# A change to a kernel

A Trainium2 kernel in Tile for eight cores. Each change is traced through the code before it is run; then its result is given, and at the end why.

## The inputs

From the reference program:

~~~python
kernel_name = 'mk_decoder_postln_d1_seqx_r8_4bc967'
~~~

The reference program's inputs, by name, type and shape, before any split over the cores:

~~~text
x: bfloat16 [32, 64, 512]
ctx_4096: bfloat16 [32, 64, 512]
L0_xattn_Wq: bfloat16 [512, 64]
L0_xattn_Wk: bfloat16 [512, 64]
L0_xattn_Wv: bfloat16 [512, 64]
L0_xattn_Wo: bfloat16 [64, 512]
L0_xattn_bo: bfloat16 [64]
L0_xattn_g: bfloat16 [1, 64, 1]
L0_ffn_w_gate: bfloat16 [1376, 512]
L0_ffn_w_up: bfloat16 [1376, 512]
L0_ffn_w_down: bfloat16 [512, 1376]
~~~

## The kernel

This version passes the check below. Parts that the changes do not touch are left out, as marked.

~~~python
# ... lines 1 to 5 stand in the diff
I16 = mybir.dt.int16
A = mybir.AluOpType
F = mybir.ActivationFunctionType
X = mybir.AxisListType
EIGHT = ("core_a", "core_b", "hbm")
GROUPS = [list(range(8))]
FFN, HID, NG = 1376, 512, 43
LIMIT = 128 * (32 + 2 * 512)
# ... lines 14 to 23 left out
class Plan:
    def __init__(self, banks, given=()):
        self.given, self.base = set(given), 0
        self.ops, self.last_w, self.readers, self.banks = [], {}, {}, banks
    def op(self, eng, dur, fn, r=(), w=(), lat=60, take=(), boost=0):
        i = len(self.ops)
        deps = set()
        for tok in r:
            if tok in self.last_w:
                deps.add(self.last_w[tok])
            else:
                assert tok in self.given, tok
        for tok in w:
            deps.update(self.readers.get(tok, ()))
            if tok in self.last_w:
                deps.add(self.last_w[tok])
        for tok in r:
            self.readers.setdefault(tok, []).append(i)
        for tok in w:
            self.last_w[tok] = i
            self.readers[tok] = []
        deps.discard(i)
        self.ops.append(dict(i=i, eng=eng, dur=dur, fn=fn, deps=deps, lat=lat, take=tuple(take), boost=boost + self.base, uses=set(r) | set(w)))
        return i
    def order(self):
        ops, n = self.ops, len(self.ops)
        succ = [[] for _ in ops]
        for o in ops:
            for d in o["deps"]:
                succ[d].append(o["i"])
        dist = [0.0] * n
        for i in reversed(range(n)):
            dist[i] = ops[i]["dur"] + ops[i]["lat"] + max((dist[k] for k in succ[i]), default=0.0)
        last_use = {}
        for o in ops:
            for tok in o["uses"]:
# ... lines 60 to 66 stand in the diff
        while ready_at:
            best = None
            for i, ra in ready_at.items():
                o = ops[i]
# ... lines 71 to 83 stand in the diff
            assert best is not None, "no bank is free"
            _, i, start = best
            o = ops[i]
            for k, ra in ready_at.items():
                p = ops[k]
                if p["eng"] == o["eng"] and not p["take"] and k != i:
                    st = max(ra, avail.get(p["eng"], 0.0))
# ... lines 91 to 104 stand in the diff
            done_at[i] = ends + o["lat"]
            for tok in o["uses"]:
# ... lines 107 to 113 stand in the diff
                if left[k] == 0:
                    ready_at[k] = max(done_at[d] for d in ops[k]["deps"])
        assert len(out) == n
        self.starts = {i: st for st, _, i in out}
        return [i for _, _, i in out]
    def emit(self):
        for i in self.order():
            self.ops[i]["fn"]()
class Direct:
    def op(self, eng, dur, fn, **kw):
        fn()
def dv(n, mode=1):
    return 70 + 1.042 * n / mode
def ac(n, aps=0):
    return 45 + 0.884 * n + 93 * aps
def kernel(tc, ins, outs):
    nc = tc.nc
# ... lines 131 to 137 stand in the diff
            if name not in tiles:
# ... lines 139 to 146 stand in the diff
        cx = T((128, 2, 512), BF, "cx")
        wqn = T((128, 4, 64), BF, "wqn")
        wkn = T((128, 4, 64), BF, "wkn")
        wvn = T((128, 4, 64), BF, "wvn")
        won = T((64, 512), BF, "won")
        bo2 = T((128, 1), BF, "bo2")
        g2 = T((128, 1), BF, "g2")
# ... lines 154 to 164 stand in the diff
        ld("xR", xR[:], x[:, :, :].rearrange("(s h) c l -> (h c) s l", h=2), lat=3500)
        wr = [ins["L0_ffn_w_gate"], ins["L0_ffn_w_up"]]
# ... lines 167 to 173 stand in the diff
        for i in range(2):
            ld("wgu%db" % i, wgu[0:48, i, 5], wr[i][640:688, :], lat=2500)
        ld("wvn", wvn[:], ins["L0_xattn_Wv"][:, :].rearrange("(j p) c -> p j c", p=128))
        ld("won", won[:], ins["L0_xattn_Wo"][:, :])
# ... lines 178 to 184 stand in the diff
        ident = T((128, 128), BF, "ident")
        ident2 = T((128, 128), BF, "ident2")
        bd = T((128, 16, 4, 32), BF, "bd")
        ones2 = T((128, 128), BF, "ones2")
# ... lines 189 to 193 left out
        negh = T((128, 1), F32, "negh")
        onef = T((128, 2), F32, "onef")
        wvo = T((65, 4, 2, 65), BF, "wvo")
        cT = T((128, 2, 4, 2, 65), BF, "cT")
# ... lines 198 to 204 stand in the diff
        P.op("POOL", 500, c_ident, w=["ident"], boost=90000)
        P.op("DVE", 100, lambda: v.tensor_scalar(out=ident2[:], in0=ident[:], scalar1=2.0, scalar2=None, op0=A.mult), r=["ident"], w=["ident2"])
        P.op("ACT", 1300, lambda: a.preload_act_table_set("natural_log_exp_and_others"), w=["table"], boost=80000)
        warm = T((128, 512), BF, "warm")
        P.op("DVE", 350, lambda: v.memset(warm[:].bitcast(F32), 0.0), w=["warm"], boost=90000)
        def c_warm():
            p_ = psum("pw")
            for _ in range(5):
                t.matmul(p_[:], warm[:, 0:128], warm[:], start=True, stop=True)
        P.op("PE", 2000, c_warm, r=["warm"], w=["pw"], take=["pw"], boost=90000)
        P.op("DVE", 1100, lambda: v.memset(bd[:].rearrange("p g l n -> p (g l n)").bitcast(F32), 0.0), w=["bd"], boost=80000)
        def c_small():
            g.memset(zb[:], 16 * 0.34657359027997264 + 2.0794415416798357)
            g.memset(epsb[:], 1e-5)
            g.memset(negh[:], -0.5)
# ... lines 220 to 222 left out
            for bh in range(2):
                for j in range(4):
                    for h2 in range(2):
                        c0 = 64 * (1 - bh)
                        g.memset(indd[64 * h2:64 * h2 + 64, bh, j, c0:c0 + 64].rearrange("p (r h) -> p r h", h=8)[:, :, 2 * j + h2], 1.0)
# ... lines 228 to 232 left out
        P.op("POOL", 2500, c_small, w=["small"], boost=30000)
        def c_zero():
            g.memset(WkT[64:128, 0, :], 0.0)
            g.memset(WkT[0:64, 1, :], 0.0)
        P.op("POOL", 1000, c_zero, w=["WkT0"], boost=60000)
        def c_zero2():
            g.memset(cT[:, :, :, :, 64:65], 1.0)
            g.memset(wvo[:], 0.0)
            g.memset(wvo[64:65, :, :, 64:65], 1.0)
        P.op("POOL", 700, c_zero2, w=["cT0", "wvo"], boost=30000)
        def c_zero3():
# ... lines 244 to 253 stand in the diff
        pe = T((128, 2, 32, 8), BF, "pe")
        pn = T((128, 2, 32, 8), BF, "pn")
        pt = T((128, 16, 32), BF, "pt")
        mx, sm = T((128, 16), F32, "mx"), T((128, 16), F32, "sm")
# ... lines 258 to 261 left out
        for hf in range(2):
            def s1_scores(hf=hf):
                psum("sc%d" % hf)
# ... lines 265 to 268 left out
            P.op("PE", 1050, s1_scores, r=["xT"], w=["sc%d" % hf], take=["sc%d" % hf], boost=B1)
        P.op("DVE", 1130, lambda: v.tensor_copy(out=xTl[:, 0:32, :], in_=xT[:, :, 0:32].rearrange("c b l -> c l b")), r=["xT"], w=["xTl0"], boost=B1 + 20000)
        P.op("POOL", 1130, lambda: g.tensor_copy(out=xTl[:, 32:64, :], in_=xT[:, :, 32:64].rearrange("c b l -> c l b")), r=["xT"], w=["xTl1"], boost=B1)
        def s1_xt():
            xtp = psum("xtp", (128, 16, 64), BF)
            for gi in range(16):
                t.transpose(xtp[:, gi, :], xTl[:, 4 * gi:4 * gi + 4, :].rearrange("c l b -> c (l b)"), ident[0:64, 0:64])
        P.op("PE", 900, s1_xt, r=["xTl0", "xTl1", "ident"], w=["xtp"], take=["xtp"], boost=B1 - 10000)
        P.op("ACT", 950, lambda: a.copy(out=XT[:], in_=bank["xtp"][:]), r=["xtp", "table"], w=["XT"], boost=50000)
        for hf in range(2):
            h_ = str(hf)
            gs_ = slice(8 * hf, 8 * hf + 8)
            P.op("DVE", dv(256), lambda hf=hf, gs_=gs_: v.tensor_reduce(out=mx[:, gs_], in_=scv(hf), axis=X.X, op=A.max), r=["sc" + h_], w=["mx" + h_], boost=B1)
            P.op("DVE", dv(256), lambda hf=hf, gs_=gs_: v.tensor_tensor(out=sd[:, gs_], in0=scv(hf), in1=mx[:, gs_].unsqueeze(2).to_broadcast([128, 8, 32]), op=A.subtract), r=["sc" + h_, "mx" + h_], w=["sd" + h_], boost=B1)
            P.op("ACT", ac(256), lambda hf=hf, gs_=gs_: a.activation(out=pe[:, hf].rearrange("p m g -> p g m"), in_=sd[:, gs_], func=F.Exp, scale=0.125), r=["sd" + h_, "table"], w=["pe" + h_], boost=B1)
            P.op("DVE", dv(256), lambda hf=hf, gs_=gs_: v.tensor_reduce(out=sm[:, gs_], in_=pe[:, hf].rearrange("p m g -> p g m"), axis=X.X, op=A.add), r=["pe" + h_], w=["sm" + h_], boost=B1)
# ... lines 285 to 288 left out
            P.op("DVE", dv(256, 2), lambda hf=hf, gs_=gs_: v.tensor_tensor(out=pn[:, hf], in0=pe[:, hf], in1=smb[:, gs_].unsqueeze(1).to_broadcast([128, 32, 8]), op=A.mult), r=["pe" + h_, "smb" + h_], w=["pn" + h_], boost=B1)
# ... lines 290 to 297 left out
                        (v if en == "DVE" else g).tensor_copy(out=o_, in_=i_)
                P.op(en, du, s1_bd, r=["pt" + h_, "bd"], w=["bd%d%d" % (hf, l4)], boost=B1)
        def c_zero5():
            g.memset(M[:].rearrange("p b j h o -> p (b j h o)").bitcast(F32), 0.0)
            g.memset(WqS[:].rearrange("p b q -> p (b q)").bitcast(F32), 0.0)
            for bh in range(2):
                for q in range(2):
                    r0 = 64 * (1 - bh) + 32 * q
                    ap = WqS[r0:r0 + 32, bh, :].rearrange("p (h d) -> p h d", d=64)
                    g.affine_select(out=ap, in_=ap, pattern=[[-1, 8], [0, 64]], compare_op=A.not_equal, fill=-1.0, base=0, channel_multiplier=1)
        M = T((128, 4, 4, 2, 64), BF, "M")
        P.op("POOL", 4000, c_zero5, r=["xTl1"], w=["M0", "WqS0"], boost=20000)
        ysend = T((128, 16, 64), BF, "ysend")
        for hf in range(2):
            def s1_x2(hf=hf):
                p_ = psum("mg%d" % hf)
                t.matmul(p_[:].rearrange("p (n l) -> p n l", n=16), ident2[:], xR[:, :, 32 * hf:32 * hf + 32], start=True, stop=False, skip_group_check=True)
            P.op("PE", 250, s1_x2, r=["ident2", "xR"], w=["mg%d" % hf], take=["mg%d" % hf], boost=B1)
            def s1_msg(hf=hf):
                mgv = bank["mg%d" % hf][:].rearrange("p (n g l) -> p g n l", n=16, g=8)
                for gg in range(8):
                    for bh in range(2):
                        rhs = bd[:, 8 * hf + gg].rearrange("p l (n h) -> p h n l", h=2)[:, bh]
                        t.matmul(mgv[64 * bh:64 * bh + 64, gg], XT[:, 8 * hf + gg, :], rhs, start=False, stop=True, skip_group_check=True)
            P.op("PE", 650, s1_msg, r=["XT", "bd%d0" % hf, "bd%d1" % hf, "bd%d2" % hf, "bd%d3" % hf, "mg%d" % hf], w=["mgx%d" % hf], boost=B1)
            for q, en in enumerate(("ACT", "DVE")):
                def s1_y(hf=hf, q=q):
                    o_ = ysend[:, 8 * q:8 * q + 8, 32 * hf:32 * hf + 32]
                    i_ = bank["mg%d" % hf][:].rearrange("p (n l) -> p n l", n=16)[:, 8 * q:8 * q + 8]
                    if q == 0:
                        a.copy(out=o_, in_=i_)
                    else:
                        v.tensor_copy(out=o_, in_=i_)
                P.op(en, 330, s1_y, r=["mgx%d" % hf, "mg%d" % hf], w=["y%d%d" % (hf, q)], boost=B1)
        yrec = T((128, 8, 2, 64), BF, "yrec")
        def exch(dst, src, stream, acq, **kw):
            with tc.collective(replica_groups=GROUPS, shared_outs=[acq], sems=1, stream=stream) as cc:
                (rs,) = cc.sems
                inc = cc.remote_dma_broadcast_einops(dst, src, remote_sem=rs, **kw)
# ... lines 337 to 349 stand in the diff
                    if eng == "ACT":
# ... lines 351 to 359 stand in the diff
                g.tensor_copy(out=WqS[sl, h, :], in_=WqT[sl, h, :])
        P.op("POOL", 1000, c_wqs, r=["Twqn", "WqS0"], w=["WqS"])
        WoT = T((128, 4, 64), BF, "WoT")
        def c_wo():
            p_ = psum("pwo", (128, 1024), BF)
            for j in range(4):
                t.transpose(p_[:, 64 * j:64 * j + 64], won[:, 128 * j:128 * j + 128], ident[0:64, 0:64])
        P.op("PE", 250, c_wo, r=["won", "ident"], w=["pwo"], take=["pwo"])
        P.op("DVE", 200, lambda: v.tensor_scalar(out=WoT[:].rearrange("p j o -> p (j o)"), in0=bank["pwo"][:, 0:256], scalar1=0.125, scalar2=None, op0=A.mult), r=["pwo"], w=["WoT"])
        def c_wvo():
            for h2 in range(2):
                p_ = psum("pv%d" % h2)
                for j in range(4):
                    t.matmul(p_[0:64, 64 * j:64 * j + 64], wvn[64 * h2:64 * h2 + 64, j, :], WoT[64 * h2:64 * h2 + 64, j, :], start=True, stop=True)
        P.op("PE", 500, c_wvo, r=["wvn", "WoT"], w=["pv0", "pv1"], take=["pv0", "pv1"])
        for h2 in range(2):
            P.op("DVE", 340, lambda h2=h2: v.tensor_copy(out=wvo[0:64, :, h2, 0:64], in_=bank["pv%d" % h2][0:64, 0:256].rearrange("p (j o) -> p j o", j=4)), r=["pv%d" % h2, "wvo"], w=["wvo%d" % h2])
        rkall = T((128, 4, 4), F32, "rkall")
        def k_m(P, b):
            pr, bh = b // 2, b % 2
            gs = T((65, 512), BF, "gs%d" % b)
            P.op("DVE", dv(512), lambda: v.tensor_copy(out=gs[:], in_=bank["gt%d%d" % (pr, bh)][0:65, :]), r=["gt%d%d" % (pr, bh)], w=["gs%d" % b])
            def mm():
                mp = psum("mp%d" % b, (128, 4, 65))
                for j in range(4):
                    for h2 in range(2):
                        t.matmul(mp[64 * h2:64 * h2 + 64, j, :], gs[:, 128 * j + 64 * h2:128 * j + 64 * h2 + 64], wvo[:, j, h2, :], start=True, stop=True)
            P.op("PE", 350, mm, r=["gs%d" % b, "wvo0", "wvo1"], w=["mp%d" % b], take=["mp%d" % b])
# ... lines 388 to 393 stand in the diff
                    t.transpose(p_[:, 128 * nt:128 * nt + 128], cx[:, pr, 128 * nt:128 * nt + 128], ident[:])
            P.op("PE", 300, c_ct, r=["cx", "ident"], w=["pct%d" % pr], take=["pct%d" % pr])
            P.op("DVE", 350, lambda pr=pr: v.tensor_copy(out=cT[:, pr, :, :, 0:64], in_=bank["pct%d" % pr][:, 0:512].rearrange("p (n h c) -> p n h c", n=4, h=2)), r=["pct%d" % pr, "cT0"], w=["cT%d" % pr])
            for nt in range(4):
                for bh in range(2):
                    k_ = "%d%d%d" % (pr, nt, bh)
                    ke = T((128, 512), BF, "ke" + k_) if pr == 0 else None
                    if pr == 0:
                        bank["ke" + k_] = ke
                    kt = bank["ke0%d%d" % (nt, bh)]
                    def k_proj(pr=pr, nt=nt, bh=bh, k_=k_):
                        t.matmul(psum("kp" + k_)[:], cx[:, pr, 128 * nt:128 * nt + 128], WkT[:, bh, :], start=True, stop=True)
                    P.op("PE", 225, k_proj, r=["cx", "Twkn"], w=["kp" + k_], take=["kp" + k_])
                    P.op("ACT", ac(512), lambda k_=k_, kt=kt: a.activation(out=kt[:], in_=bank["kp" + k_][:], func=F.Exp), r=["kp" + k_, "table"], w=["ke%d%d" % (nt, bh)])
                    def k_g(pr=pr, nt=nt, bh=bh, kt=kt):
                        if nt == 0:
                            psum("gt%d%d" % (pr, bh))
                        t.matmul(bank["gt%d%d" % (pr, bh)][0:65, :], cT[:, pr, nt, bh, :], kt[:], start=(nt == 0), stop=(nt == 3))
                    gt = "gt%d%d" % (pr, bh)
# ... lines 413 to 428 stand in the diff
        BW = 15000
        for i in range(2):
            nm = "w%d" % i
            wv_ = wgu[:, i].rearrange("p r (q j) -> p (r q) j", j=32)
            am = T((128, 24), BF, "am" + nm)
            P.op("DVE", dv(768), lambda am=am, wv_=wv_: v.tensor_reduce(out=am[:], in_=wv_, axis=X.X, op=A.max, apply_absolute_value=True), r=["wgu%da" % i, "wgu%db" % i], w=["am" + nm], boost=BW)
            pw, iv = scales(P, nm, am, 24, BW)
            zw = T((128, 768), BF, "z" + nm)
            zv = zw[:].rearrange("p (q j) -> p q j", j=32)
            P.op("POOL", 1500, lambda zv=zv, wv_=wv_, iv=iv: g.tensor_tensor(out=zv, in0=wv_, in1=bcj(iv[:], 24), op=A.mult), r=["iv" + nm], w=["z" + nm], boost=BW)
            rounding(P, "z" + nm, zw[:], 768, BW)
            P.op("POOL", 1500, lambda zv=zv, pw=pw: g.tensor_tensor(out=zv, in0=zv, in1=bcj(pw[:], 24), op=A.mult), r=["pw" + nm], w=["z" + nm], boost=BW)
            def w_t(zw=zw, i=i):
                p_ = psum("pwt%d" % i, (128, 1024), BF)
                for r_ in range(6):
                    rows = 128 if r_ < 5 else 48
                    t.transpose(p_[:, 128 * r_:128 * r_ + rows], zw[0:rows, 128 * r_:128 * r_ + 128], ident[0:rows, 0:rows])
            P.op("PE", 400, w_t, r=["z" + nm, "ident"], w=["pwt%d" % i], take=["pwt%d" % i], boost=BW)
            P.op("DVE", 440, lambda i=i: v.tensor_copy(out=wsend[:, i], in_=bank["pwt%d" % i][:, 0:688]), r=["pwt%d" % i], w=["ws%d" % i], boost=BW)
        wg = T((128, 2, 8, 688), BF, "wg")
        P.op("POOL", 60, lambda: exch(wg[:], wsend[:], "wg", wg[:], repeat="R p t f -> S p t R f"), r=["ws0", "ws1"], w=["wg"], lat=9500, boost=BW)
        amd = T((128, 22), BF, "amd")
        P.op("DVE", dv(704), lambda: v.tensor_reduce(out=amd[:], in_=wd[:], axis=X.X, op=A.max, apply_absolute_value=True), r=["wd0", "wd1"], w=["amd"])
        pwd, ivd = scales(P, "d", amd, 22)
        zd = T((128, 22, 32), BF, "zd")
        P.op("POOL", 1450, lambda: g.tensor_tensor(out=zd[:], in0=wd[:], in1=bcj(ivd[:], 22), op=A.mult), r=["ivd"], w=["zd"])
        rounding(P, "zd", zd[:].rearrange("p q j -> p (q j)"), 704)
        P.op("DVE", dv(704), lambda: v.tensor_tensor(out=qd[:].rearrange("p j q -> p q j"), in0=zd[:], in1=bcj(pwd[:], 22), op=A.mult), r=["zd", "pwd"], w=["qd"])
# ... lines 457 to 473 left out
        wdn = T((128, 8, 11, 64), BF, "wdn")
        P.op("POOL", 60, lambda: exch(wdn[:].rearrange("p R c o -> p R (c o)"), dsend[:].rearrange("p c o -> p (c o)"), "wd", wdn[:], repeat="R p f -> S p R f"), r=["dsend"], w=["wdn"], lat=5500)
        bog, bof, gf = T((128, 1), F32, "bog"), T((128, 1), F32, "bof"), T((128, 1), F32, "gf")
# ... lines 477 to 481 left out
        def norm(P, nm, src, tok, dst, dtok, n_apply):
            st, ag, ln_ = T((128, 6), F32, "st" + nm), T((128, 2), F32, "ag" + nm), T((128, 1), F32, "ln" + nm)
# ... lines 484 to 488 left out
                P.op("DVE", n_apply, lambda o_=o_, i_=i_: v.tensor_scalar(out=o_, in0=i_, scalar1=ag[:, 0:1], scalar2=ln_[:], op0=A.subtract, op1=A.mult), r=[tok, "ln" + nm, "ag" + nm], w=[dtok])
        x1s, x2s, yos, oalls = [], [], [], []
        for pr in range(2):
# ... lines 492 to 495 left out
        def q_fast(P, pr):
            p_ = str(pr)
            yv = yrec[:, :, pr, :]
            x1f = x1s[pr]
            norm(P, "a" + p_, yv, "yrec", [(T((128, 8, 64), BF, "x1" + p_)[:], yv)], "x1" + p_, 330)
            R = T((128, 2, 512), BF, "R" + p_)
            def q_r():
                g.tensor_copy(out=R[0:64, 0], in_=x1f[0:64])
                g.tensor_copy(out=R[64:128, 1], in_=x1f[64:128])
            P.op("POOL", 1000, q_r, r=["x1" + p_], w=["Rx" + p_])
            Ed = [T((128, 512), BF, "Ed%d%d" % (pr, i)) for i in range(3)]
            En = [T((128, 512), BF, "En%d%d" % (pr, i)) for i in range(3)]
            lnd, lb = T((128, 512), F32, "lnd" + p_), T((128, 512), BF, "lb" + p_)
            for i in range(8):
                j, bh = i // 2, i % 2
                k_ = "%d%d" % (pr, i)
                e, et = Ed[i % 3], "Ed%d%d" % (pr, i % 3)
                P.op("PE", 265, lambda j=j, bh=bh, k_=k_: t.matmul(psum("qp" + k_)[:], WqT[:, bh, 128 * j:128 * j + 128], x1f, start=True, stop=True), r=["Twqn", "x1" + p_], w=["qp" + k_], take=["qp" + k_])
                P.op("ACT", ac(512), lambda e=e, k_=k_: a.activation(out=e[:], in_=bank["qp" + k_][:], func=F.Exp), r=["qp" + k_], w=[et])
                def q_d(i=i, j=j, bh=bh, e=e):
                    if i == 0:
                        psum("dn" + p_)
                    t.matmul(bank["dn" + p_][:], indd[:, bh, j], e[:], start=(i == 0), stop=(i == 7))
                P.op("PE", 265, q_d, r=[et, "small"] + (["dn" + p_] if i else []), w=["dn" + p_], take=[] if i else ["dn" + p_])
            P.op("ACT", ac(512), lambda: a.activation(out=lnd[:], in_=bank["dn" + p_][:], func=F.Ln), r=["dn" + p_], w=["lnd" + p_])
            P.op("DVE", dv(512, 2), lambda: v.tensor_copy(out=lb[:], in_=lnd[:]), r=["lnd" + p_], w=["lb" + p_])
            for bh in range(2):
                sl = slice(64 * (1 - bh), 64 * (1 - bh) + 64)
                P.op("DVE", dv(512), lambda sl=sl, bh=bh: v.scalar_tensor_tensor(out=R[sl, bh], in0=lb[sl], scalar=nmask[sl], in1=lnd[sl], op0=A.mult, op1=A.add), r=["lb" + p_, "lnd" + p_, "small"], w=["Rl%d%d" % (pr, bh)])
            fl = T((128, 512), BF, "fl" + p_)
            P.op("POOL", 1200, lambda: g.tensor_tensor(out=lnd[:], in0=lb[:], in1=lb[:], op=A.mult), r=["Rl%d0" % pr, "Rl%d1" % pr, "lb" + p_], w=["lnd" + p_], boost=-20000)
            P.op("POOL", 1850, lambda: g.tensor_scalar(out=fl[:], in0=lnd[:], scalar1=1560.0, scalar2=None, op0=A.is_le), r=["lnd" + p_], w=["fl" + p_], boost=-20000)
            for i in range(8):
                j, bh = i // 2, i % 2
                k_ = "%d%d" % (pr, i)
                e, et = En[i % 3], "En%d%d" % (pr, i % 3)
                P.op("PE", 265, lambda j=j, bh=bh, k_=k_: t.matmul(psum("qn" + k_)[:], WqS[:, bh, 128 * j:128 * j + 128], R[:, bh], start=True, stop=True), r=["WqS", "Rx" + p_, "Rl%d%d" % (pr, bh)], w=["qn" + k_], take=["qn" + k_])
                P.op("ACT", ac(512), lambda e=e, k_=k_: a.activation(out=e[:], in_=bank["qn" + k_][:], func=F.Exp), r=["qn" + k_], w=[et])
                def q_o(i=i, j=j, bh=bh, e=e):
                    if i == 0:
                        psum("ot" + p_)
                    t.matmul(bank["ot" + p_][:], M[:, 2 * pr + bh, j].rearrange("p h o -> p (h o)"), e[:], start=(i == 0), stop=(i == 7))
                P.op("PE", 265, q_o, r=[et, "M%d" % (2 * pr + bh)] + (["ot" + p_] if i else []), w=["ot" + p_], take=[] if i else ["ot" + p_])
        def k_safe(b):
            pr, bh = b // 2, b % 2
            et = T((128, 4, 512), BF, "et")
            for j in range(4):
                ks, pp = psum("ks"), psum("kst", (128, 1024), BF)
                nm, e = T((128, 1), F32, "nmx"), T((128, 512), BF, "esafe")
# ... lines 545 to 547 left out
                for nt in range(4):
                    t.transpose(pp[:, 128 * nt:128 * nt + 128], e[:, 128 * nt:128 * nt + 128], ident[:])
                v.tensor_copy(out=et[:, :, 128 * j:128 * j + 128], in_=pp[:, 0:512].rearrange("p (n q) -> p n q", n=4))
            gt = psum("gt%d%d" % (pr, bh))
            for nt in range(4):
                t.matmul(gt[0:65, :], cT[:, pr, nt, bh, :], et[:, nt, :], start=(nt == 0), stop=(nt == 3))
        def q_safe(pr):
            ot = psum("ot%d" % pr)
            ET = T((128, 4, 512), BF, "et")
            for bh in range(2):
                for nt in range(4):
                    qs, pp = psum("ks"), psum("kst", (128, 1024), BF)
                    m8, e, sd8 = T((128, 8), F32, "m8"), T((128, 512), BF, "esafe"), T((128, 512), F32, "sd8")
                    t.matmul(qs[:], x1s[pr][:, 128 * nt:128 * nt + 128], WqT[:, bh, :], start=True, stop=True)
                    h8 = lambda ap: ap.rearrange("p (h d) -> p h d", d=64)
                    v.tensor_reduce(out=m8[:], in_=h8(qs[:]), axis=X.X, op=A.max)
                    v.tensor_tensor(out=h8(sd8[:]), in0=h8(qs[:]), in1=m8[:].unsqueeze(2).to_broadcast([128, 8, 64]), op=A.subtract)
                    a.activation(out=sd8[:], in_=sd8[:], func=F.Exp)
                    v.tensor_reduce(out=m8[:], in_=h8(sd8[:]), axis=X.X, op=A.add)
                    v.reciprocal(out=m8[:], in_=m8[:])
                    v.tensor_tensor(out=h8(e[:]), in0=h8(sd8[:]), in1=m8[:].unsqueeze(2).to_broadcast([128, 8, 64]), op=A.mult)
                    for j in range(4):
                        t.transpose(pp[:, 128 * j:128 * j + 128], e[:, 128 * j:128 * j + 128], ident[:])
                    v.tensor_copy(out=ET[:, :, 128 * nt:128 * nt + 128], in_=pp[:, 0:512].rearrange("p (j n) -> p j n", j=4))
                for j in range(4):
                    t.matmul(ot[:], M[:, 2 * pr + bh, j].rearrange("p h o -> p (h o)"), ET[:, j, :], start=(bh == 0 and j == 0), stop=(bh == 1 and j == 3))
        def post(P, pr):
            p_ = str(pr)
            x1f, x2 = x1s[pr], x2s[pr]
# ... lines 577 to 583 stand in the diff
            P.op("ACT", ac(512, 1), lambda lns=lns, rr=rr: a.activation(out=rr[:], in_=lns[:], func=F.Exp, scale=-0.5, bias=zb[:]), r=["lns" + p_, "small"], w=["rr" + p_])
# ... lines 585 to 640 stand in the diff
                        pp = psum("pt" + nm, (128, 1024), BF)
# ... lines 642 to 673 stand in the diff
        def f_ok():
            rk_ = rkall[:].rearrange("p b j -> p (b j)")
            g.tensor_scalar(out=okf[:, 2:18], in0=rk_, scalar1=2.0 ** -57, scalar2=None, op0=A.is_ge)
            g.tensor_scalar(out=okf[:, 18:34], in0=rk_, scalar1=2.0 ** 57, scalar2=None, op0=A.is_le)
        P.op("POOL", 200, f_ok, r=["rk0", "rk1", "rk2", "rk3"], w=["okf"])
        for pr in range(2):
            def f_cnt(pr=pr):
                p_ = psum("cn%d" % pr)
                for k in range(4):
                    t.matmul(p_[:, 0:1], tiles["fl%d" % pr][:, 128 * k:128 * k + 128], onef[:, 1:2].bitcast(BF)[:, 0:1], start=(k == 0), stop=(k == 3))
            P.op("PE", 200, f_cnt, r=["fl%d" % pr, "small"], w=["cn%d" % pr], take=["cn%d" % pr])
            P.op("DVE", 70, lambda pr=pr: v.tensor_copy(out=okf[:, pr:pr + 1], in_=bank["cn%d" % pr][:, 0:1]), r=["cn%d" % pr], w=["ok%d" % pr])
        P.op("PE", 200, lambda: t.matmul(psum("ok")[0:1, 0:34], onef[:, 0:1], okf[:], start=True, stop=True), r=["okf", "ok0", "ok1", "small"], w=["ok"], take=["ok"])
        def f_sum():
# ... lines 688 to 696 stand in the diff
                k_m(D, b)
# ... lines 698 to 705 stand in the diff
        P2.emit()
~~~

## The check

Each version is built for the chip and then run in the instruction-level simulator with its race detector on. The run must end, and the outputs must be finite and agree with the reference within bounds. A version can fail by a data race, a semaphore race, a deadlock, NaN or inf, wrong values, a read of memory that it has not written, or a refusal by the build. The simulator fills memory that was never written with NaN and refuses most reads of bytes that still belong to an earlier tile. Tile gives a tile its slot at its first write; tiles of one tag take their slots in the order in which the code first writes them, while other ready work may be reordered; a deadlock over slots is found when the kernel is built. The race detector takes semaphore waits and drains, with what follows from them, as order. Queue order serves between TensorE's matmuls and transposes, except in the row-tile case below; on another engine it does not order a compute instruction's write after an earlier compute instruction's read, whatever the distance. It also counts as data races, when nothing orders them, two engines on one PSUM bank and 32-partition quadrant, reads included; two matmuls from different row tiles of one tiling mode into one bank and quadrant; and two Pool instructions in which different Q7 cores both read or both write the same 16 partitions, the cores being counted from each operand's start partition. A wait on an engine's compute instruction covers its earlier compute instructions. Most reads of SBUF or PSUM bytes last written under another tensor's name are refused, padding included.

## Change 1, to the kernel above

~~~diff
--- before.py
+++ after.py
@@ -1,5 +1,6 @@
 from concourse import mybir
 import concourse.bass as bass
+from concourse.dve_ops import TENSOR_MUL_SAT
 BF = mybir.dt.bfloat16
 F32 = mybir.dt.float32
 F32R = mybir.dt.float32r
@@ -60,7 +61,8 @@
                 last_use.setdefault(tok, []).append(o["i"])
         taken = {tok for o in ops for tok in o["take"]}
         pending = {tok: len(set(last_use[tok])) for tok in taken}
-        free, frees = self.banks, []
+        free = [(0.0, b) for b in range(self.banks)]
+        self.bank_of = {}
         avail, done_at, left = {}, {}, [len(o["deps"]) for o in ops]
         ready_at = {i: 0.0 for i in range(n) if left[i] == 0}
         out = []
@@ -71,13 +73,9 @@
                 start = max(ra, avail.get(o["eng"], 0.0))
                 need = len(o["take"])
                 if need:
-                    fr = sorted(frees)
-                    if free >= need:
-                        pass
-                    elif free + len(fr) >= need:
-                        start = max(start, fr[need - free - 1])
-                    else:
+                    if len(free) < need:
                         continue
+                    start = max(start, sorted(free)[need - 1][0])
                 key = (start, -(dist[i] + o["boost"]), i)
                 if best is None or key < best[0]:
                     best = (key, i, start)
@@ -91,14 +89,10 @@
                     if st < start + 0.35 * o["dur"] and dist[k] + p["boost"] > dist[i] + o["boost"] + 1500:
                         i, start = k, st
                         o = ops[i]
-            need = len(o["take"])
-            while need:
-                if free:
-                    free -= 1
-                else:
-                    frees.sort()
-                    frees.pop(0)
-                need -= 1
+            for tok in o["take"]:
+                bk = min(free)
+                free.remove(bk)
+                self.bank_of[tok] = bk[1]
             ends = start + o["dur"]
             avail[o["eng"]] = ends
             del ready_at[i]
@@ -107,7 +101,7 @@
                 if tok in pending:
                     pending[tok] -= 1
                     if pending[tok] == 0:
-                        frees.append(done_at[i])
+                        free.append((done_at[i], self.bank_of[tok]))
             out.append((start, len(out), i))
             for k in succ[i]:
                 left[k] -= 1
@@ -131,7 +125,7 @@
     v, g, a, t, s = nc.vector, nc.gpsimd, nc.scalar, nc.tensor, nc.sync
     x, ctx = ins["x"], ins["ctx_4096"]
     out = outs[0]
-    P = Plan(7)
+    P = Plan(8)
     with tc.sbuf_pool(name="sb", bufs=1) as sb, tc.psum_pool(name="ps", bufs=1) as ps, tc.manual_schedule():
         tiles = {}
         def T(shape, dt, name):
@@ -139,8 +133,16 @@
                 tiles[name] = sb.tile(list(shape), dt, name=name)
             return tiles[name]
         bank = {}
+        plan, turn = [P], [0]
         def psum(tok, shape=(128, 512), dt=F32):
-            bank[tok] = ps.tile(list(shape), dt, name="bank", tag="bank", bufs=8)
+            if plan[0] is None:
+                if tok[:2] in ("gt", "ot"):
+                    n = 6 if tok[0] == "g" else 7
+                else:
+                    n, turn[0] = turn[0], (turn[0] + 1) % 6
+            else:
+                n = plan[0].bank_of[tok]
+            bank[tok] = ps.tile(list(shape), dt, name="bank%d" % n, tag="bank%d" % n, bufs=1)
             return bank[tok]
         xT = T((64, 32, 64), BF, "xT")
         xR = T((128, 16, 64), BF, "xR")
@@ -154,11 +156,11 @@
         wgu = T((128, 2, 6, 128), BF, "wgu")
         wd = T((128, 22, 32), BF, "wd")
         DMA = 2000
-        def load(eng, name, dur, lat, dst, src):
-            P.op(name, dur, lambda: eng.dma_start(out=dst, in_=src), w=[dst_tok[0]], lat=lat)
+        order = [2000000]
         def ld(tok, dst, src, eng="SP", dur=560, lat=2000, w=None):
             e = {"SP": s, "ACT": a, "POOL": g}[eng]
-            P.op(eng, dur, lambda: e.dma_start(out=dst, in_=src), w=[tok], lat=lat, boost=50000)
+            order[0] -= 10000
+            P.op(eng, dur, lambda: e.dma_start(out=dst, in_=src), w=[tok], lat=lat, boost=order[0])
         ld("xT", xT[:], x[:, :, :].rearrange("b c l -> c b l"))
         ld("wkn", wkn[:], ins["L0_xattn_Wk"][:, :].rearrange("(j p) c -> p j c", p=128))
         ld("cx", cx[:], ctx[:, :, :].rearrange("(p h) c n -> (h c) p n", h=2))
@@ -167,7 +169,7 @@
         def c_zero0():
             g.memset(wgu[32:64, :, 5], 0.0)
             g.memset(wgu[64:128, :, 5], 0.0)
-            g.memset(wd[64:128, 21:22], 0.0)
+            g.memset(wd[64:128, 0:1], 0.0)
         P.op("POOL", 600, c_zero0, w=["wgu0b", "wgu1b", "wd1"], boost=90000)
         for i in range(2):
             ld("wgu%da" % i, wgu[:, i, 0:5], wr[i][0:640, :].rearrange("(r p) c -> p r c", p=128), lat=3500)
@@ -178,7 +180,7 @@
         ld("wqn", wqn[:], ins["L0_xattn_Wq"][:, :].rearrange("(j p) c -> p j c", p=128))
         wdr = ins["L0_ffn_w_down"][:, :].rearrange("p (g j) -> p g j", j=32)
         ld("wd0", wd[0:64], wdr[:, 0:22])
-        ld("wd1", wd[64:128, 0:21], wdr[:, 22:43])
+        ld("wd1", wd[64:128, 1:22], wdr[:, 22:43])
         for h in range(2):
             ld("bo%d" % h, bo2[64 * h:64 * h + 64], ins["L0_xattn_bo"][:].rearrange("(c o) -> c o", o=1))
             ld("g%d" % h, g2[64 * h:64 * h + 64], ins["L0_xattn_g"][:, :, :].rearrange("a c o -> (a c) o"))
@@ -198,7 +200,6 @@
         WqT = T((128, 2, 512), BF, "WqT")
         WkT = T((128, 2, 512), BF, "WkT")
         qd = T((128, 32, 22), BF, "qd")
-        hh = [T((128, 2, 32, 22), BF, "hh%d" % p) for p in range(2)]
         def c_ident():
             g.memset(ident[:], 1.0)
             g.affine_select(out=ident[:], in_=ident[:], pattern=[[-1, 128]], compare_op=A.is_equal, fill=0.0, base=0, channel_multiplier=1)
@@ -244,10 +245,6 @@
             g.memset(WqT[64:128, 0, :], 0.0)
             g.memset(WqT[0:64, 1, :], 0.0)
         P.op("POOL", 1000, c_zero3, w=["WqT0"], boost=55000)
-        def c_zero4():
-            for p_ in range(2):
-                g.memset(hh[p_][:, 1, :, 21:22], 0.0)
-        P.op("POOL", 200, c_zero4, w=["hpad"])
         B1 = 100000
         xTl = T((64, 64, 32), BF, "xTl")
         XT = T((128, 16, 64), BF, "XT")
@@ -337,13 +334,13 @@
                 cc.wait_inc(rs, inc, acquire=[acq])
         P.op("POOL", 60, lambda: exch(yrec[:].rearrange("p R q l -> p R (q l)"), ysend[:].rearrange("p (S q) l -> p S (q l)", S=8), "y", yrec[:], rearrange="R p S f -> S p R f"),
              r=["y00", "y01", "y10", "y11"], w=["yrec"], lat=2500, boost=B1)
-        def c_wt(w_, tok, dst, btok, eng):
+        def c_wt(w_, tok, dst, btok, eng, bo):
             def pe_():
                 p_ = psum("p" + tok, (128, 1024), BF)
                 for h in range(2):
                     for j in range(4):
                         t.transpose(p_[64 * h:64 * h + 64, 128 * j:128 * j + 128], w_[:, j, :], ident[:])
-            P.op("PE", 500, pe_, r=[tok, "ident"], w=["p" + tok], take=["p" + tok])
+            P.op("PE", 500, pe_, r=[tok, "ident"], w=["p" + tok], take=["p" + tok], boost=bo)
             def ev():
                 for h in range(2):
                     sl = slice(64 * h, 64 * h + 64)
@@ -351,9 +348,9 @@
                         a.copy(out=dst[sl, h, :], in_=bank["p" + tok][sl, 0:512])
                     else:
                         v.tensor_copy(out=dst[sl, h, :], in_=bank["p" + tok][sl, 0:512])
-            P.op(eng, 1000 if eng == "ACT" else 700, ev, r=["p" + tok, btok, "table"], w=["T" + tok])
-        c_wt(wkn, "wkn", WkT, "WkT0", "ACT")
-        c_wt(wqn, "wqn", WqT, "WqT0", "DVE")
+            P.op(eng, 1000 if eng == "ACT" else 700, ev, r=["p" + tok, btok, "table"], w=["T" + tok], boost=bo)
+        c_wt(wkn, "wkn", WkT, "WkT0", "ACT", 95000)
+        c_wt(wqn, "wqn", WqT, "WqT0", "DVE", 45000)
         def c_wqs():
             for h in range(2):
                 sl = slice(64 * h, 64 * h + 64)
@@ -388,6 +385,7 @@
             P.op("DVE", 120, lambda: v.reciprocal(out=rkall[:, b, :], in_=bank["mp%d" % b][:, :, 64]), r=["mp%d" % b], w=["rk%d" % b])
             P.op("DVE", 340, lambda: v.tensor_tensor(out=M[:, b, :, bh, :], in0=bank["mp%d" % b][:, :, 0:64], in1=rkall[:, b, :].unsqueeze(2).to_broadcast([128, 4, 64]), op=A.mult), r=["mp%d" % b, "rk%d" % b, "M0"], w=["M%d" % b])
         for pr in range(2):
+            P.base = 45000 - 3000 * pr
             def c_ct(pr=pr):
                 p_ = psum("pct%d" % pr, (128, 1024), BF)
                 for nt in range(4):
@@ -413,16 +411,18 @@
                     P.op("PE", 225, k_g, r=["ke%d%d" % (nt, bh), "cT%d" % pr] + ([gt] if nt else []), w=[gt], take=[gt] if nt == 0 else [])
             for bh in range(2):
                 k_m(P, 2 * pr + bh)
+        P.base = 0
         def scales(P, nm, am, G, bo=0):
             pw, iv = T((128, G), BF, "pw" + nm), T((128, G), BF, "iv" + nm)
             P.op("DVE", 80, lambda: v.tensor_scalar(out=am[:], in0=am[:], scalar1=2.0 ** -100, scalar2=None, op0=A.max), w=["am" + nm], boost=bo)
             P.op("DVE", 80, lambda: v.tensor_scalar(out=pw[:].bitcast(I16), in0=am[:].bitcast(I16), scalar1=0x7F80, scalar2=None, op0=A.bitwise_and), r=["am" + nm], w=["pw" + nm], boost=bo)
             P.op("DVE", 80, lambda: v.tensor_scalar(out=iv[:].bitcast(I16), in0=pw[:].bitcast(I16), scalar1=-1.0, scalar2=32512.0, op0=A.mult, op1=A.add), r=["pw" + nm], w=["iv" + nm], boost=bo)
             return pw, iv
-        def rounding(P, tok, z, n, bo=0):
+        def rounding(P, tok, z, n, bo=0, clamp=True):
             P.op("DVE", dv(n, 4), lambda: v.tensor_scalar(out=z.bitcast(I16), in0=z.bitcast(I16), scalar1=MAGIC, scalar2=MAGIC, op0=A.add, op1=A.subtract), w=[tok], boost=bo)
             P.op("DVE", dv(n, 4), lambda: v.tensor_scalar(out=z, in0=z, scalar1=192.0, scalar2=192.0, op0=A.add, op1=A.subtract), w=[tok], boost=bo)
-            P.op("DVE", dv(n, 4), lambda: v.tensor_scalar(out=z, in0=z, scalar1=1.875, scalar2=-1.875, op0=A.min, op1=A.max), w=[tok], boost=bo)
+            if clamp:
+                P.op("DVE", dv(n, 4), lambda: v.tensor_scalar(out=z, in0=z, scalar1=1.875, scalar2=-1.875, op0=A.min, op1=A.max), w=[tok], boost=bo)
         def bcj(ap, G):
             return ap.unsqueeze(2).to_broadcast([ap.shape[0], G, 32])
         wsend = T((128, 2, 688), BF, "wsend")
@@ -577,7 +577,10 @@
             zg, sq, rr, y2 = (T((128, 512), BF, n_ + p_) for n_ in ("zg", "sq", "rr", "y2"))
             lns = T((128, 512), F32, "lns" + p_)
             P.op("ACT", ac(512, 1), lambda pr=pr, sq=sq: a.activation(out=sq[:], in_=bank["ot%d" % pr][:], func=F.Square, bias=bof[:]), r=["ot" + p_, "bog"], w=["sq" + p_])
-            P.op("DVE", 720, lambda pr=pr, zg=zg: v.tensor_scalar(out=zg[:], in0=bank["ot%d" % pr][:], scalar1=gf[:], scalar2=bog[:], op0=A.mult, op1=A.add), r=["ot" + p_, "bog"], w=["zg" + p_])
+            if pr == 0:
+                P.op("DVE", 720, lambda: v.tensor_scalar(out=zg[:], in0=bank["ot%d" % pr][:], scalar1=gf[:], scalar2=bog[:], op0=A.mult, op1=A.add), r=["ot" + p_, "bog"], w=["zg" + p_])
+            else:
+                P.op("ACT", 664, lambda: a.activation(out=zg[:], in_=bank["ot%d" % pr][:], func=F.Identity, scale=gf[:], bias=bog[:]), r=["ot" + p_, "bog"], w=["zg" + p_], boost=-3000)
             P.op("PE", 225, lambda pr=pr, sq=sq: t.matmul(psum("ss%d" % pr)[:], ones2[:], sq[:], start=True, stop=True), r=["sq" + p_, "small"], w=["ss" + p_], take=["ss" + p_])
             P.op("DVE", dv(512), lambda pr=pr, lns=lns: v.tensor_scalar(out=lns[:], in0=bank["ss%d" % pr][:], scalar1=1e-24, scalar2=None, op0=A.max), r=["ss" + p_], w=["lns" + p_])
             P.op("ACT", ac(512), lambda lns=lns: a.activation(out=lns[:], in_=lns[:], func=F.Ln, scale=65536.0), w=["lns" + p_])
@@ -585,56 +588,58 @@
             P.op("DVE", dv(512, 2), lambda zg=zg, rr=rr: v.tensor_tensor(out=rr[:], in0=zg[:], in1=rr[:], op=A.mult), r=["zg" + p_], w=["rr" + p_])
             P.op("DVE", dv(512, 2), lambda y2=y2, rr=rr, x1f=x1f: v.tensor_tensor(out=y2[:], in0=rr[:], in1=x1f, op=A.add), r=["rr" + p_, "x1" + p_], w=["y2" + p_])
             norm(P, "b" + p_, y2[:], "y2" + p_, [(x2[:], y2[:])], "x2" + p_, 330)
-        def ffn(P, pr):
+        def quant(P, pr):
             p_ = str(pr)
-            x2, yo = x2s[pr], yos[pr]
+            x2 = x2s[pr]
             x2v = x2[:].rearrange("p (q j) -> p q j", j=32)
             am2 = T((128, 16), BF, "amx" + p_)
-            P.op("DVE", dv(512), lambda am2=am2, x2v=x2v: v.tensor_reduce(out=am2[:], in_=x2v, axis=X.X, op=A.max, apply_absolute_value=True), r=["x2" + p_], w=["amx" + p_])
+            P.op("DVE", dv(512), lambda: v.tensor_reduce(out=am2[:], in_=x2v, axis=X.X, op=A.max, apply_absolute_value=True), r=["x2" + p_], w=["amx" + p_])
             pw2, iv2 = scales(P, "x" + p_, am2, 16)
             z2 = T((128, 512), BF, "z2" + p_)
             z2v = z2[:].rearrange("p (q j) -> p q j", j=32)
-            P.op("DVE", dv(512), lambda z2v=z2v, x2v=x2v, iv2=iv2: v.tensor_tensor(out=z2v, in0=x2v, in1=bcj(iv2[:], 16), op=A.mult), r=["x2" + p_, "ivx" + p_], w=["z2" + p_])
-            rounding(P, "z2" + p_, z2[:], 512)
-            P.op("DVE", dv(512), lambda z2v=z2v, pw2=pw2: v.tensor_tensor(out=z2v, in0=z2v, in1=bcj(pw2[:], 16), op=A.mult), r=["pwx" + p_], w=["z2" + p_])
-            def f_xt(z2=z2, pr=pr):
+            P.op("DVE", dv(512), lambda: v.custom_op(TENSOR_MUL_SAT, out=z2v, in0=x2v, in1=bcj(iv2[:], 16), s0=1.875, s1=-1.875), r=["x2" + p_, "ivx" + p_], w=["z2" + p_])
+            rounding(P, "z2" + p_, z2[:], 512, clamp=False)
+            P.op("DVE", dv(512), lambda: v.tensor_tensor(out=z2v, in0=z2v, in1=bcj(pw2[:], 16), op=A.mult), r=["pwx" + p_], w=["z2" + p_])
+            def f_xt():
                 pp = psum("pxt%d" % pr, (128, 1024), BF)
                 for k in range(4):
                     t.transpose(pp[:, 128 * k:128 * k + 128], z2[:, 128 * k:128 * k + 128], ident[:])
             P.op("PE", 300, f_xt, r=["z2" + p_, "ident"], w=["pxt" + p_], take=["pxt" + p_])
             xq = T((128, 4, 128), BF, "xq" + p_)
-            P.op("ACT", ac(512), lambda xq=xq, pr=pr: a.copy(out=xq[:].rearrange("p k t -> p (k t)"), in_=bank["pxt%d" % pr][:, 0:512]), r=["pxt" + p_], w=["xq" + p_])
-            hv = hh[pr]
+            P.op("ACT", ac(512), lambda: a.copy(out=xq[:].rearrange("p k t -> p (k t)"), in_=bank["pxt%d" % pr][:, 0:512]), r=["pxt" + p_], w=["xq" + p_])
+        def ffn(P, pr):
+            p_ = str(pr)
+            x2, yo, xq = x2s[pr], yos[pr], tiles["xq%d" % pr]
+            hv = T((128, 2, 32, 22), BF, "hv" + p_)
             zh = T((128, 2, 32, 22), BF, "zh" + p_)
-            amh = T((128, 2, 22), BF, "amh" + p_)
             hq = T((128, 11, 128), BF, "hq" + p_)
+            P.op("PE", 225, lambda: t.matmul(psum("dp%d" % pr)[:], ident[:], x2[:], start=True, stop=False, skip_group_check=True), r=["x2" + p_, "ident"], w=["dp" + p_], take=["dp" + p_])
             for c in range(4):
-                hf, g0 = c // 2, 11 * (c % 2)
-                n = 11 if c < 3 else 10
-                fw = 32 * n
+                hf, j0 = c // 2, 16 * (c % 2)
                 k_ = "%d%d" % (pr, c)
                 for i in range(2):
-                    def f_mm(i=i, c=c, k_=k_, fw=fw, xq=xq):
+                    def f_mm(i=i, hf=hf, j0=j0, k_=k_):
                         pp = psum("%s%s" % ("gu"[i], k_))
                         for k in range(4):
-                            rhs = wg[:, i, 2 * k:2 * k + 2].rearrange("p h f -> p (h f)")[:, 352 * c:352 * c + fw]
-                            t.matmul(pp[:, 0:fw], xq[:, k, :], rhs, start=(k == 0), stop=(k == 3))
-                    P.op("PE", 620, f_mm, r=["xq" + p_, "wg"], w=["%s%s" % ("gu"[i], k_)], take=["%s%s" % ("gu"[i], k_)])
-                sg = T((128, 352), BF, "sg" + k_)
-                P.op("ACT", ac(fw), lambda sg=sg, k_=k_, fw=fw: a.activation(out=sg[:, 0:fw], in_=bank["g" + k_][:, 0:fw], func=F.Silu), r=["g" + k_], w=["sg" + k_])
-                P.op("DVE", dv(fw), lambda sg=sg, k_=k_, fw=fw, hv=hv, hf=hf, g0=g0, n=n: v.tensor_tensor(
-                    out=hv[:, hf].rearrange("p j q -> p q j")[:, g0:g0 + n],
-                    in0=sg[:, 0:fw].rearrange("p (q j) -> p q j", j=32),
-                    in1=bank["u" + k_][:, 0:fw].rearrange("p (q j) -> p q j", j=32), op=A.mult), r=["sg" + k_, "u" + k_, "hpad"], w=["h" + k_])
+                            w_ = wg[:, i, 2 * k:2 * k + 2].rearrange("p h f -> p (h f)").rearrange("p (q j) -> p j q", j=32)
+                            t.matmul(pp[:, 0:352], xq[:, k, :], w_[:, j0:j0 + 16, 21 * hf:21 * hf + 22], start=(k == 0), stop=(k == 3))
+                    P.op("PE", 720, f_mm, r=["xq" + p_, "wg"], w=["%s%s" % ("gu"[i], k_)], take=["%s%s" % ("gu"[i], k_)])
+                sg, su = T((128, 352), BF, "sg" + k_), T((128, 352), BF, "su" + k_)
+                hc = hv[:, hf, j0:j0 + 16].rearrange("p j q -> p (j q)")
+                P.op("ACT", ac(352), lambda sg=sg, k_=k_: a.activation(out=sg[:], in_=bank["g" + k_][:, 0:352], func=F.Silu), r=["g" + k_, "stable"], w=["sg" + k_])
+                P.op("ACT", ac(352), lambda su=su, k_=k_: a.copy(out=su[:], in_=bank["u" + k_][:, 0:352]), r=["u" + k_], w=["su" + k_])
+                en, eo, du = ("POOL", g, 800) if pr == 0 else ("DVE", v, 255)
+                P.op(en, du, lambda eo=eo, hc=hc, sg=sg, su=su: eo.tensor_tensor(out=hc, in0=sg[:], in1=su[:], op=A.mult), r=["sg" + k_, "su" + k_], w=["h" + k_])
                 if c % 2 == 1:
                     nm = "h%d%d" % (pr, hf)
                     hs = ["h%d%d" % (pr, c - 1), "h" + k_]
                     amf = T((128, 22), BF, "am" + nm)
-                    P.op("DVE", dv(704), lambda hv=hv, hf=hf, amf=amf: v.tensor_reduce(out=amf[:], in_=hv[:, hf].rearrange("p j q -> p q j"), axis=X.X, op=A.max, apply_absolute_value=True), r=hs, w=["am" + nm])
+                    P.op("DVE", dv(704), lambda hf=hf, amf=amf: v.tensor_reduce(out=amf[:], in_=hv[:, hf].rearrange("p j q -> p q j"), axis=X.X, op=A.max, apply_absolute_value=True), r=hs, w=["am" + nm])
                     pwh, ivh = scales(P, nm, amf, 22)
-                    P.op("DVE", dv(704, 2), lambda hv=hv, hf=hf, zh=zh, ivh=ivh: v.tensor_tensor(out=zh[:, hf], in0=hv[:, hf], in1=ivh[:].unsqueeze(1).to_broadcast([128, 32, 22]), op=A.mult), r=hs + ["iv" + nm], w=["z" + nm])
+                    en, eo, du = ("POOL", g, 1550) if pr == 0 else ("DVE", v, dv(704, 2))
+                    P.op(en, du, lambda eo=eo, hf=hf, ivh=ivh: eo.tensor_tensor(out=zh[:, hf], in0=hv[:, hf], in1=ivh[:].unsqueeze(1).to_broadcast([128, 32, 22]), op=A.mult), r=hs + ["iv" + nm], w=["z" + nm])
                     rounding(P, "z" + nm, zh[:, hf].rearrange("p j q -> p (j q)"), 704)
-                    P.op("DVE", dv(704, 2), lambda hf=hf, zh=zh, pwh=pwh: v.tensor_tensor(out=zh[:, hf], in0=zh[:, hf], in1=pwh[:].unsqueeze(1).to_broadcast([128, 32, 22]), op=A.mult), r=["pw" + nm], w=["z" + nm])
+                    P.op(en, du, lambda eo=eo, hf=hf, pwh=pwh: eo.tensor_tensor(out=zh[:, hf], in0=zh[:, hf], in1=pwh[:].unsqueeze(1).to_broadcast([128, 32, 22]), op=A.mult), r=["pw" + nm], w=["z" + nm])
                     c0, c1 = (0, 5) if hf == 0 else (5, 11)
                     zf = zh[:].rearrange("p h j q -> p (h j q)")
                     def f_ht(zf=zf, c0=c0, c1=c1, nm=nm):
@@ -642,32 +647,32 @@
                         for cc in range(c0, c1):
                             t.transpose(pp[:, 128 * (cc - c0):128 * (cc - c0) + 128], zf[:, 128 * cc:128 * cc + 128], ident[:])
                     P.op("PE", 60 * (c1 - c0), f_ht, r=["z%s" % nm, "zh%d0" % pr, "ident"], w=["pt" + nm], take=["pt" + nm])
-                    P.op("ACT", ac(128 * (c1 - c0)), lambda hq=hq, c0=c0, c1=c1, nm=nm: a.copy(out=hq[:, c0:c1].rearrange("p c t -> p (c t)"), in_=bank["pt" + nm][:, 0:128 * (c1 - c0)]), r=["pt" + nm], w=["hq" + nm])
-                    def f_dn(hq=hq, c0=c0, c1=c1, pr=pr):
-                        if c0 == 0:
-                            psum("dp%d" % pr)
+                    P.op("ACT", ac(128 * (c1 - c0)), lambda c0=c0, c1=c1, nm=nm: a.copy(out=hq[:, c0:c1].rearrange("p c t -> p (c t)"), in_=bank["pt" + nm][:, 0:128 * (c1 - c0)]), r=["pt" + nm], w=["hq" + nm])
+                    def f_dn(c0=c0, c1=c1):
                         for cc in range(c0, c1):
-                            t.matmul(bank["dp%d" % pr][:].rearrange("p (R o) -> p R o", R=8), hq[:, cc, :], wdn[:, :, cc, :], start=(cc == 0), stop=(cc == 10))
-                    P.op("PE", 225 * (c1 - c0), f_dn, r=["hq" + nm, "wdn"] + (["dp" + p_] if hf else []), w=["dp" + p_], take=[] if hf else ["dp" + p_])
-            y3 = T((128, 512), F32, "y3" + p_)
-            P.op("DVE", dv(512), lambda y3=y3, pr=pr, x2=x2: v.tensor_tensor(out=y3[:], in0=bank["dp%d" % pr][:], in1=x2[:], op=A.add), r=["dp" + p_, "x2" + p_], w=["y3" + p_])
+                            t.matmul(bank["dp%d" % pr][:].rearrange("p (R o) -> p R o", R=8), hq[:, cc, :], wdn[:, :, cc, :], start=False, stop=(cc == 10), skip_group_check=True)
+                    P.op("PE", 225 * (c1 - c0), f_dn, r=["hq" + nm, "wdn", "dp" + p_], w=["dp" + p_])
             st, ag, rs_ = T((128, 6), F32, "stc" + p_), T((128, 2), F32, "agc" + p_), T((128, 1), F32, "rsc" + p_)
-            P.op("DVE", dv(512), lambda st=st, y3=y3: v.bn_stats(out=st[:], in_=y3[:]), r=["y3" + p_], w=["stc" + p_])
-            P.op("DVE", 80, lambda st=st, ag=ag: v.bn_aggr(out=ag[:], in_=st[:]), r=["stc" + p_], w=["agc" + p_])
-            P.op("DVE", 80, lambda rs_=rs_, ag=ag: v.tensor_scalar(out=rs_[:], in0=ag[:, 1:2], scalar1=1e-5, scalar2=None, op0=A.add), r=["agc" + p_], w=["rsc" + p_])
-            P.op("POOL", 510, lambda rs_=rs_: g.tensor_tensor(out=rs_[:], in0=rs_[:], in1=negh[:], op=A.pow), r=["small"], w=["rsc" + p_])
-            P.op("DVE", 460, lambda yo=yo, y3=y3, ag=ag, rs_=rs_: v.tensor_scalar(out=yo[:], in0=y3[:], scalar1=ag[:, 0:1], scalar2=rs_[:], op0=A.subtract, op1=A.mult), r=["y3" + p_, "agc" + p_, "rsc" + p_], w=["yo" + p_])
+            P.op("DVE", dv(512), lambda: v.bn_stats(out=st[:], in_=bank["dp%d" % pr][:]), r=["dp" + p_], w=["stc" + p_])
+            P.op("DVE", 80, lambda: v.bn_aggr(out=ag[:], in_=st[:]), r=["stc" + p_], w=["agc" + p_])
+            P.op("DVE", 80, lambda: v.tensor_scalar(out=rs_[:], in0=ag[:, 1:2], scalar1=1e-5, scalar2=None, op0=A.add), r=["agc" + p_], w=["rsc" + p_])
+            P.op("POOL", 510, lambda: g.tensor_tensor(out=rs_[:], in0=rs_[:], in1=negh[:], op=A.pow), r=["small"], w=["rsc" + p_])
+            P.op("DVE", 600, lambda: v.tensor_scalar(out=yo[:], in0=bank["dp%d" % pr][:], scalar1=ag[:, 0:1], scalar2=rs_[:], op0=A.subtract, op1=A.mult), r=["dp" + p_, "agc" + p_, "rsc" + p_], w=["yo" + p_])
         def send(P, pr):
             p_, oall, yo = str(pr), oalls[pr], yos[pr]
             P.op("POOL", 60, lambda: exch(oall[:], yo[:], "o" + p_, oall[:], repeat="R p f -> S p R f"), r=["yo" + p_], w=["oall" + p_], lat=3500)
             ov = out[:, :, :].rearrange("(R q h) c l -> q (h c) R l", q=2, h=2)[pr]
             P.op("SP", 560, lambda: s.dma_start(out=ov, in_=oall[:]), r=["oall" + p_], w=["out" + p_], lat=5000)
-        for pr in range(2):
-            P.base = 30000 * (1 - pr)
-            q_fast(P, pr)
-            post(P, pr)
         P.base = 30000
-        ffn(P, 0)
+        q_fast(P, 0)
+        P.base = 25000
+        q_fast(P, 1)
+        P.base = 20000
+        post(P, 0)
+        P.base = 15000
+        post(P, 1)
+        P.base = 10000
+        quant(P, 0)
         P.base = 0
         okf = T((128, 34), F32, "okf")
         oki = T((1, 1), I32, "oki")
@@ -688,9 +693,11 @@
             with nc.allow_low_precision(reason="a count of flags"):
                 v.tensor_reduce(out=oki[:], in_=bank["ok"][0:1, 0:34], axis=X.X, op=A.add)
         P.op("DVE", 100, f_sum, r=["ok"], w=["oki"])
+        val = []
+        P.op("LOAD", 0, lambda: val.append(nc.values_load(oki[:], min_val=0, max_val=LIMIT)), r=["oki", "ot1"], w=["val"])
         P.emit()
-        val = nc.values_load(oki[:], min_val=0, max_val=LIMIT)
-        with tc.If(val < LIMIT):
+        plan[0] = None
+        with tc.If(val[0] < LIMIT):
             D = Direct()
             for b in range(4):
                 k_safe(b)
@@ -698,8 +705,13 @@
             for pr in range(2):
                 q_safe(pr)
                 post(D, pr)
-            ffn(D, 0)
-        P2 = Plan(7, given=P.last_w)
+            quant(D, 0)
+        P2 = plan[0] = Plan(8, given=P.last_w)
+        P2.op("ACT", 1300, lambda: a.preload_act_table_set("silu_and_others"), w=["stable"])
+        P2.base = 20000
+        quant(P2, 1)
+        P2.base = 0
+        ffn(P2, 0)
         send(P2, 0)
         ffn(P2, 1)
         send(P2, 1)
~~~

### Trace

1. The hunks, in the diff's order:
   - Import of `TENSOR_MUL_SAT`.
   - `Plan.order`: `free` becomes a list of (time, bank); `bank_of` is recorded.
   - `Plan(7)` becomes `Plan(8)`. `psum` uses eight tags `bank0`..`bank7`, `bufs=1`; with `plan[0] is None`, `gt` takes 6, `ot` takes 7, the rest rotate over 0..5.
   - `ld` boosts fall by 10000 per load.
   - `wd` pad moves from slot 21 to slot 0 of partitions 64:128; the load goes to 1:22.
   - `hh`, `c_zero4` and `hpad` removed.
   - `c_wt` boosts; `P.base` around the context part.
   - `rounding` gains `clamp`.
   - `post`: `zg` of pr 1 on ScalarE.
   - `ffn` split into `quant` and `ffn`: strided gate/up reads, `su` tiles, Pool products for pr 0, residual added by a matmul into `dp`.
   - Plan order, a `LOAD` op, the safe branch, and a `silu_and_others` preload.

2. Bank bookkeeping. `emit` iterates `self.order()`, which returns only after the whole order is made, so `bank_of` is complete before the first `fn`. First trip: `free` is (0,0)..(0,7); the first taker gets `min(free)`, bank 0. `pw` has one user, so `pending` goes 1 to 0 in that trip and bank 0 returns with `done_at`. A two-bank take, `pv0`/`pv1`, pops twice and waits for `sorted(free)[1][0]`. The swap loop admits only `not p["take"]`, so a swapped op pops nothing. Each printed `psum(tok)` has a matching `take`: `pwkn`, `pct0`, `kp000`, `qp00`, `ss0`, `pxt0`, `g00`, `u00`, `pth00`, `dp0`, `cn0`, `ok`. Lines 290-297 and 457-473 are left out.

3. Can a tag with `bufs=1` deadlock? A bank returns to `free` only when every op naming the token is already ordered. The next tile of that tag is therefore first written after the old tile's last access in emission order. Readers name their token: `s1_y` has `mg`, `k_m` has `gt` and `mp`, `yo` has `dp`. No cycle follows.

4. Can `assert best is not None` fire? Holders that need further banks include `mg0`, `mg1`, the four `gt`, `dn0`, `dn1`, `ot0` and `ot1`. `dn` needs `yrec`, so both `mg` are finished by then; `ot0` needs `M0`, so `gt00` is finished. Mutual holding among these is at most about six, leaving banks for `kp`, `qp` and the `pv` pair. `ot1` now lasts until `val`, which needs `cn0`, `cn1`, `ok`; these are transient. In P2 only `dp0` and `dp1` persist. No jam is seen.

5. Bank collisions and row tiles. A new tile waits for the old tile's release, which depends on all its accessors, so a reader of one token does not meet a writer of the next. `pw` has no reader, but its successor is another TensorE write; its `warm` operands use all 128 rows, so it is not one row tile of a smaller mode beside another of that mode. `c_wvo` uses rows 0:64 and 64:128 but puts them in two banks. Safe.

6. The safe branch. `k_safe` calls `psum("ks")`, `psum("kst")` with turns 0/1, 2/3, 4/5, 0/1; `gt` sits in 6; `k_m` takes the next turn. In `q_safe`, `ot` stays in 7 over eight pairs of transient banks, then `post(D, pr)` reads it before the next `ot`. `quant(D, 0)` rewrites `xq0` after both posts. Pair 1 needs no `quant` there, since `quant(P2, 1)` comes after the branch.

7. `LOAD`. `val.append(...)` runs during `P.emit()`, so `val[0]` exists at `tc.If`. `oki` is written by `f_sum`, which precedes it by token. Engines that load the value wait for `oki`; is anything `oki` needs emitted later on them? Its ancestors are all ordered earlier, the order being topological. No hang.

8. The `wd` pad. Pad slot 0 on 64:128 is zeroed, and `wdr[:, 22:43]` has 21 groups for 1:22. Memset and DMA touch disjoint columns, and `amd` names `wd0` and `wd1`. The zero group gets the 2^-100 floor; iv is 2^100 and 0 times it is 0. On the activation side hf=0 reads groups 0..21 and hf=1 reads `21*hf:21*hf+22`, 21..42. Group 21 occurs twice, but the second copy meets the zero slot 0, and it is finite. Groups 22..42 meet slots 1..21. The sum is right.

9. `f_mm` operands. `w_` views 1376 elements as (j 32, q 43), steps 1 and 32; the slice is 16 by 22, 352 columns, at most 1408 bytes in one bank. For c=3: j 16..31, q 21..42; the largest offset is 42*32+31=1375, inside. The output is flat `pp[:, 0:352]` against a [128,16,22] moving operand, with the same element order (j q). Whether the builder wants equal ranks is not printed; counts agree. A wide stride costs speed only.

10. `hv` writes. c=0 writes hf 0, j 0:16; c=1 j 16:32; c=2 and 3 do hf 1. All 22 slots of every j are written, so removing `hpad` leaves no unwritten byte. `hc` is contiguous, 352. The old (j q) layout of `zh` is kept, so the transposes and `wdn` still agree.

11. Pool work. `sg` and `su` are SBUF bf16, as are `zh`, `hv`, `ivh`; the Trainium skill's PSUM page bars GpSimd from PSUM, and `su` is copied out by ScalarE for this. All operands start at partition 0, so each Q7 core stays on its own 16. `u` is now rounded to bf16 before the product; `h` was already rounded to bf16, so the added error is of the same size.

12. Residual through PE. The `dp` op writes `ident.T @ x2` over 512 columns with `start=True`; each `f_dn` uses `start=False`. By the Trainium skill's PSUM page, the first clears the bank's bits and sets those it writes, so the rest add. Token `dp` orders the opening matmul, hf 0 (cc 0..4) and hf 1 (5..10, stop at 10). `x2` is bf16, and the identity passes it exactly. `bn_stats` and `yo` read PSUM with one tensor input; `ag` and `rs_` are SBUF scalars. Legal.

13. Clamp before rounding. The limit 1.875 is on the rounding grid: min and max are 1.875 before, and rounding cannot lift a value at or below it past it. So clamp first gives the old result, taking `TENSOR_MUL_SAT` as multiply, then saturate between `s1` and `s0`. Its definition is left out. Operands are two SBUF bf16 streams on the same partitions.

14. Closures and tokens. In `post` and `quant`, `pr`, `zg`, `z2` are locals per call. In `ffn` the loop names `hf`, `j0`, `k_`, `eo`, `ivh`, `nm`, `c0` are bound as defaults. P2 reads `x20`, `x21`, `xq0`, `wg`, `wdn`, `ident`, `small` from P's `last_w`; `xq1` is created by `quant(P2, 1)` before `ffn(P2, 1)`; `stable` precedes each Silu. `Identity` takes [128,1] scale and bias, which ScalarE allows.

15. Space. `su` adds eight 704-byte tiles, 5632 bytes; `y3` frees 4096 and `amh` 176; `hv` replaces `hh`. Net growth is about 1.4 KB; the full total cannot be formed.

16. Weighing. No printed line yields a fault. The riskiest new access is the reuse of a fixed bank under `bufs=1`; it closes with `free.append((done_at[i], self.bank_of[tok]))`, reached only after the last use. What remains open is the builder's view of the flat output against the 3-D moving operand and of the custom operation. The forecast is a pass.

Verdict before the run: it passes the check (chance of passing: 77 in 100).

### Result

The version passed the check.

## Why change 1 passed

A near version deadlocked:

~~~text
concourse.bass_interp.DeadlockException: Deadlock detected!
Tile bank0_1280 (needed by I-1288, InstMatmult from kernel.py::567) is waiting for a slot of tag 'bank0' (without tag= or offset=, a tile's tag is its name) of pool 'ps' (bufs=1); all of that tag's slots are held by bank0_1174.
If the tiles on a line above must be live at the same time, raise bufs= for their tag or give some of them another tag.
Core 0, ins I-1289, InstMatmult from kernel.py::567 deadlocked waiting for instruction I-1288, InstMatmult from kernel.py::567 to start in instruction I-1289
[cut]
~~~

From that version to this one:

~~~diff
--- before.py
+++ after.py
@@ -137,5 +137,8 @@
         def psum(tok, shape=(128, 512), dt=F32):
             if plan[0] is None:
-                n, turn[0] = turn[0], (turn[0] + 1) % 8
+                if tok[:2] in ("gt", "ot"):
+                    n = 6 if tok[0] == "g" else 7
+                else:
+                    n, turn[0] = turn[0], (turn[0] + 1) % 6
             else:
                 n = plan[0].bank_of[tok]
~~~

The easiest place to break was the safe branch, where `plan[0] is None` and no bookkeeping decides which bank is free. In `q_safe` the tile from `psum("ot%d" % pr)` gets its slot at its first matmul, after the four pairs of bh=0. It must keep that slot through the four `ks`/`kst` pairs of bh=1, then the last accumulating matmuls, then the reads in `post`. The line `n = 6 if tok[0] == "g" else 7`, with `% 6` for the rest, keeps it alone in bank 7.

With `% 8` the counter shares all banks. Each `k_safe` plus `k_m` moves it ten places (eight, then `gt`, then `mp`), so four move it 40, back to 0, and `ot0` is `bank0`. Pairs then run 1/2, 3/4, 5/6, 7/0 for each bh. In bh=1, nt=3, `kst` asks for `bank0`, held by `ot`, whose later matmuls need the `ET` that this `kst` fills: a cycle. The message fits: `bank0_1280` waits on `bank0_1174` at an `InstMatmult` of line 567. By the diffs' line numbers that is the transpose into `pp` in `q_safe`, line 570 in this version and three lines higher in the near one. The rule is the message's own: with `bufs=1`, a tag's one slot must be released before its next tile is written.

On a chip. No chip run of this version is shown, and a pass in the simulator leaves that open.

The trace in hindsight. The forecast was right, and step 6 decided it by keeping `ot` in 7 and the transients in 0..5. Step 6 is false in "`ot` stays in 7 over eight pairs": the slot comes at the first write, so it is held over the four pairs of bh=1. Its turns "0/1, 2/3, 4/5, 0/1" hold only for b=0 and b=2; for b=1 and b=3 they are 3/4, 5/0, 1/2, 3/4, which changes nothing in the outcome. Step 16 is false in saying the riskiest access "closes with `free.append((done_at[i], self.bank_of[tok]))`": the safe branch never uses that list, and the 6/7 split closes it. Step 3 argues from the plan alone, so its "No cycle follows" does not cover that branch. Step 2's "Each printed `psum(tok)` has a matching `take`" is likewise false of `ks` and `kst`, which only the safe branch uses and which have none. Step 13 rested on the unseen `TENSOR_MUL_SAT`; step 9 left the operand ranks open. The pass shows that the build and the simulator accept both, with outputs within bounds; it does not show the exact definition of `TENSOR_MUL_SAT`.

To carry over. When one shared pool of PSUM slots becomes per-bank tags with `bufs=1`, walk every path that picks a bank by a rotating counter, and check that no later tile lands on the tag of an accumulator that is still live.
